# A change to a kernel

A Trainium2 kernel in Tile. Each change is traced through the code before it is run; then its result is given, and at the end why.

## The inputs

The reference program's inputs, by name, type and shape:

~~~text
x: float32 [4, 512, 256]
ctx_1024: float32 [4, 512, 256]
g_xattn: float32 [2]
g_ffn: float32 [2]
L0_xattn_wq: float32 [256, 256]
L0_xattn_bq: float32 [256]
L0_xattn_wk: float32 [256, 256]
L0_xattn_bk: float32 [256]
L0_xattn_wv: float32 [256, 256]
L0_xattn_bv: float32 [256]
L0_xattn_wo: float32 [256, 256]
L0_xattn_bo: float32 [256]
L0_xattn_pos_bias: float32 [512, 512]
L0_xattn_gamma: float32 [256]
L0_xattn_beta: float32 [256]
L0_xattn_w1: float32 [256, 1024]
L0_xattn_b1: float32 [1024]
L0_xattn_w2: float32 [1024, 256]
L0_xattn_b2: float32 [256]
L0_ffn_w_router: float32 [8, 256]
L0_ffn_w1_stack: float32 [8, 256, 256]
L0_ffn_w2_stack: float32 [8, 256, 256]
L0_ffn_ws1: float32 [512, 256]
L0_ffn_ws2: float32 [256, 512]
L1_xattn_Wq: float32 [256, 256]
L1_xattn_Wk: float32 [256, 256]
L1_xattn_Wv: float32 [256, 256]
L1_xattn_gru_wih: float32 [768, 256]
L1_xattn_gru_whh: float32 [768, 256]
L1_xattn_gru_bih: float32 [768]
L1_xattn_gru_bhh: float32 [768]
L1_xattn_slot_norm_w: float32 [256]
L1_xattn_input_norm_w: float32 [256]
L1_ffn_router_w: float32 [8, 256]
L1_ffn_gate_w: float32 [8, 256, 512]
L1_ffn_gate_b: float32 [8, 512]
L1_ffn_up_w: float32 [8, 256, 512]
L1_ffn_up_b: float32 [8, 512]
L1_ffn_down_w: float32 [8, 512, 256]
L1_ffn_down_b: float32 [8, 256]
~~~

## The kernel

This version passes the check below. Parts that the changes do not touch are left out, as marked.

~~~python
from contextlib import ExitStack
import concourse.bass as bass
import concourse.tile as tile
from concourse import mybir
from concourse.masks import make_identity
from concourse._compat import with_exitstack
FP = mybir.dt.float32
AF = mybir.ActivationFunctionType
ALU = mybir.AluOpType
AX = mybir.AxisListType
P = 128
B, T, D = 4, 512, 256
NT = T // P
ND = D // P
H = 1024
NH = H // P
E = 8
FS = 512
FF = 512
# ... lines 20 to 25 stand in the diff
    "bq": 2, "bk": 2, "b1": NH, "snw": 2, "inw": 2, "bih": 6, "bhh": 6,
    "gate_b": E * NFF, "up_b": E * NFF,
}
COL_AT = {}
_at = 0
for _k, _n in COL_VECS.items():
    COL_AT[_k] = _at
    _at += _n
COL_W = _at
@with_exitstack
def flamingo_kernel(
    ctx: ExitStack, tc: tile.TileContext,
    x, cx, rows, cols, wqkvo, pos_bias, w1, w2,
    router0, w1_stack, w2_stack, ws1, ws2,
    wqkv1, wih, whh,
    router1, gate_w, up_w, down_w, down_b, out,
):
# ... lines 43 to 49 stand in the diff
    ps_tok = ctx.enter_context(tc.tile_pool(name="ps_tok", bufs=2, space=PSUM))
    def mm_tile():
        return ps_mm.tile([P, T], FP, tag="mm", name="mm")
    def tr_tile():
        return ps_tr.tile([P, T], FP, tag="tr", name="tr")
    def tok_tile():
        return ps_tok.tile([P, 2, D], FP, tag="tok", name="tok")
    def chunked(w):
        return w.rearrange("(n p) f -> p n f", p=P)
    def load_w(name, *parts):
        n = sum(w.shape[0] // P for w in parts)
        f = parts[0].shape[1]
        t = wst.tile([P, n, f], FP, tag="w", name=name)
        at = 0
        for w in parts:
            k = w.shape[0] // P
            nc.sync.dma_start(out=t[:, at : at + k, :], in_=chunked(w))
            at += k
        return t
    xs, cs = [], []
    for b in range(B):
        xt = const.tile([P, NT, D], FP, tag=f"x{b}", name=f"x{b}")
        ct = const.tile([P, NT, D], FP, tag=f"c{b}", name=f"c{b}")
        xs.append(xt)
        cs.append(ct)
    def load_tokens(b):
        nc.sync.dma_start(out=xs[b], in_=chunked(x[b]))
        nc.sync.dma_start(out=cs[b], in_=chunked(cx[b]))
    load_tokens(0)
    row_t = const.tile([P, ROW_W], FP, tag="rows", name="row_t")
    nc.scalar.dma_start(out=row_t, in_=rows.partition_broadcast(P))
    col_t = const.tile([P, COL_W], FP, tag="cols", name="col_t")
    nc.scalar.dma_start(out=col_t, in_=cols)
    ident = const.tile([P, P], FP, tag="ident", name="ident")
    make_identity(nc, ident)
    ones = const.tile([P, P], FP, tag="ones", name="ones")
    nc.gpsimd.memset(ones, 1.0)
    mhalf = const.tile([P, NT], FP, tag="mhalf", name="mhalf")
    nc.gpsimd.memset(mhalf, -0.5)
    rev = const.tile([P, E], FP, tag="rev", name="rev")
    for e in range(E):
        nc.gpsimd.memset(rev[:, e : e + 1], float(E - e))
    def row(name):
        i = ROW_VECS.index(name) * D
        return row_t[:, i : i + D]
    def row_b(name, n=NT):
        return row(name).unsqueeze(1).to_broadcast([P, n, D])
    def col(name, i):
        j = COL_AT[name] + i
        return col_t[:, j : j + 1]
    tg = const.tile([P, 4], FP, tag="tg", name="tg")
    nc.scalar.activation(tg, row_t[:, ROW_W - 4 :], AF.Tanh)
    nbq = const.tile([P, ND], FP, tag="nbq", name="nbq")
    nc.vector.tensor_scalar(
        nbq, col_t[:, COL_AT["bq"] : COL_AT["bq"] + ND], -1.0, None, ALU.mult
    )
    brz = const.tile([P, 4], FP, tag="brz", name="brz")
    nc.vector.tensor_tensor(
# ... lines 108 to 113 stand in the diff
    wqkv1_t = const.tile([P, 3 * ND, D], FP, tag="wqkv1", name="wqkv1_t")
    flip = [0]
    def evac(dst, src):
        flip[0] ^= 1
        if flip[0]:
            nc.scalar.copy(dst, src)
        else:
            nc.vector.tensor_copy(dst, src)
    def rsqrt4(dst, src, mul, eps):
        ve = small.tile([P, NT], FP, tag="ve", name="ve")
        nc.vector.tensor_scalar(ve, src, mul, eps, ALU.mult, ALU.add)
        nc.gpsimd.tensor_tensor(dst, ve, mhalf, ALU.pow)
    def layernorm(dst, src):
        st = small.tile([P, NT, 6], FP, tag="st", name="st")
        mv = small.tile([P, NT, 2], FP, tag="mv", name="mv")
        for i in range(NT):
            nc.vector.bn_stats(st[:, i, :], src[:, i, :])
            nc.vector.bn_aggr(mv[:, i, :], st[:, i, :])
        rs = small.tile([P, NT], FP, tag="rs", name="rs")
        rsqrt4(rs, mv[:, :, 1], 1.0, 1e-5)
        for i in range(NT):
            nc.vector.tensor_scalar(
                dst[:, i, :], src[:, i, :], mv[:, i, 0:1], rs[:, i : i + 1],
                ALU.subtract, ALU.mult,
            )
    def transpose_tokens(dst, src):
        for c in range(ND):
            tp = tr_tile()
            for i in range(NT):
                nc.tensor.transpose(
                    tp[:, i * P : (i + 1) * P], src[:, i, c * P : (c + 1) * P], ident
                )
            evac(dst[:, c, :], tp)
    def project(acc, pairs):
        for k, (lhsT, rhs) in enumerate(pairs):
            nc.tensor.matmul(acc, lhsT, rhs, start=(k == 0), stop=(k == len(pairs) - 1))
    def feat(w, at, c):
# ... lines 151 to 206 stand in the diff
        wqkvo_t = ap.tile([P, 4 * ND, D], FP, tag="wqkvo", name="wqkvo_t")
        nc.sync.dma_start(out=wqkvo_t, in_=chunked(wqkvo))
        for b in range(1, B):
            load_tokens(b)
        ewT = ap.tile([P, NT, T], FP, tag="ewT", name="ewT")
        pw = ap.tile([P, NT, T], FP, tag="h1T", name="pw", bufs=2)
        nc.scalar.dma_start(out=pw, in_=chunked(pos_bias))
        w1_t = load_w("w1_t", w1)
        w2_t = load_w("w2_t", w2)
        ws_t = load_w("ws_t", ws1)
        ws2_t = load_w("ws2_t", ws2)
        nc.sync.dma_start(out=rw0, in_=chunked(router0))
        def window():
            nc.gpsimd.affine_select(
                out=pw, in_=pw, compare_op=ALU.is_ge, fill=0.0,
                base=WIN - 1, channel_multiplier=1, pattern=[[P, NT], [-1, T]],
            )
            nc.gpsimd.affine_select(
                out=pw, in_=pw, compare_op=ALU.is_ge, fill=0.0,
                base=WIN - 1, channel_multiplier=-1, pattern=[[-P, NT], [1, T]],
            )
            nm = small.tile([P, NT], FP, tag="nm", name="nm")
            nc.vector.tensor_reduce(nm, pw, AX.X, ALU.max, negate=True)
            for i in range(NT):
                nc.scalar.activation(pw[:, i, :], pw[:, i, :], AF.Exp, bias=nm[:, i : i + 1])
            for j in range(NT):
                tp = tr_tile()
                for i in range(NT):
                    nc.tensor.transpose(
                        tp[:, i * P : (i + 1) * P], pw[:, i, j * P : (j + 1) * P], ident
                    )
                evac(ewT[:, j, :], tp)
        def wq(c, o):
            return feat(wqkvo_t, c, o)
        def wk(c, o):
            return feat(wqkvo_t, ND + c, o)
# ... lines 243 to 247 left out
        def a1(b):
            emb = ap.tile([P, NT, D], FP, tag="emb", name="emb", bufs=3)
            layernorm(emb, xs[b])
            nc.gpsimd.tensor_tensor(emb, emb, cs[b], ALU.add)
# ... lines 252 to 254 left out
            for o in range(ND):
                kp = mm_tile()
                project(kp, [(wk(c, o), embT[:, c, :]) for c in range(ND)])
                mk = small.tile([P, 1], FP, tag="mk", name="mk")
                nc.vector.tensor_reduce(mk, kp, AX.X, ALU.max)
                nc.vector.tensor_tensor(mk, mk, col("bk", o), ALU.add)
                nb = small.tile([P, 1], FP, tag="nb", name="nb")
                nc.vector.tensor_tensor(nb, col("bk", o), mk, ALU.subtract)
                nc.scalar.activation(ekT[:, o, :], kp, AF.Exp, bias=nb)
            enq = ap2.tile([P, ND, T], FP, tag="enq", name="enq")
            for o in range(ND):
                qp = mm_tile()
                project(qp, [(wq(c, o), embT[:, c, :]) for c in range(ND)])
                nc.scalar.activation(enq[:, o, :], qp, AF.Exp, bias=nbq[:, o : o + 1], scale=-1.0)
            ek = ap2.tile([P, NT, D], FP, tag="ek", name="ek")
            ekv = ap2.tile([P, NT, D], FP, tag="ekv", name="ekv")
            for g in range(NT // 2):
                two = slice(2 * g, 2 * g + 2)
                vp = tok_tile()
                for k in range(2):
                    project(
                        vp[:, k, :],
                        [(tokens(embT, c, 2 * g + k), wv(c)) for c in range(ND)],
                    )
                nc.vector.tensor_tensor(ekv[:, two, :], vp, row_b("bv", 2), ALU.add)
                tp = tr_tile()
# ... lines 281 to 290 left out
        def a2(b):
            emb, ek, ekv, enq = A[b]
            yT = ap.tile([P, ND, T], FP, tag="yT", name="yT")
            for o in range(ND):
                dp = mm_tile()
                project(dp, [(feat(ek, j, o), ewT[:, j, :]) for j in range(NT)])
                npm = mm_tile()
                project(npm, [(feat(ekv, j, o), ewT[:, j, :]) for j in range(NT)])
                t1 = ap2.tile([P, T], FP, tag="t1", name="t1")
                nc.vector.scalar_tensor_tensor(t1, enq[:, o, :], 1.0, dp, ALU.add, ALU.mult)
                nc.vector.reciprocal(t1, t1)
                nc.vector.tensor_tensor(yT[:, o, :], npm, t1, ALU.mult)
            for g in range(NT // 2):
                op = tok_tile()
                for k in range(2):
                    project(
                        op[:, k, :],
                        [(tokens(yT, c, 2 * g + k), wo(c)) for c in range(ND)],
                    )
                two = slice(2 * g, 2 * g + 2)
                nc.vector.tensor_tensor(emb[:, two, :], op, emb[:, two, :], ALU.add)
            layernorm(emb, emb)
            nc.gpsimd.tensor_tensor(emb, emb, row_b("gamma"), ALU.mult)
            nc.gpsimd.tensor_tensor(emb, emb, row_b("beta"), ALU.add)
            aT = ap2.tile([P, ND, T], FP, tag="aT", name="aT")
            transpose_tokens(aT, emb)
            nc.gpsimd.tensor_tensor(emb, emb, row_b("b2"), ALU.add)
            A[b] = [emb, aT]
        def a3(b):
            emb, aT = A.pop(b)
            halves = []
            for hh in range(2):
                h1T = ap.tile([P, NH // 2, T], FP, tag="h1T", name="h1T", bufs=2)
                halves.append(h1T)
                for f in range(NH // 2):
                    fc = hh * (NH // 2) + f
                    hp = mm_tile()
                    project(hp, [(feat(w1_t, c, fc), aT[:, c, :]) for c in range(ND)])
                    nc.scalar.activation(h1T[:, f, :], hp, AF.Relu, bias=col("b1", fc))
            for g in range(NT // 2):
                fp = tok_tile()
                for k in range(2):
                    project(
                        fp[:, k, :],
                        [
                            (tokens(halves[fc // 4], fc % 4, 2 * g + k), w2_t[:, fc, :])
                            for fc in range(NH)
                        ],
                    )
                two = slice(2 * g, 2 * g + 2)
                nc.vector.tensor_tensor(emb[:, two, :], fp, emb[:, two, :], ALU.add)
            layernorm(emb, emb)
            nc.gpsimd.tensor_tensor(emb, emb, row_b("gamma"), ALU.mult)
            nc.gpsimd.tensor_tensor(emb, emb, row_b("beta"), ALU.add)
            nc.vector.scalar_tensor_tensor(
                xs[b], emb, tg[:, 0:1], xs[b], ALU.mult, ALU.add
            )
        window()
        for s in range(B + 2):
            if s < B:
                a1(s)
            if 0 <= s - 1 < B:
# ... lines 353 to 363 stand in the diff
    with tc.tile_pool(name="b1", bufs=1) as bp1, tc.tile_pool(name="b2", bufs=2) as bp2:
        def relu2(dst, hp):
# ... lines 366 to 381 stand in the diff
                project(hp, [(feat(ws_t, c, f), xnT[:, c, :]) for c in range(ND)])
                relu2(hs[:, f, :], hp)
            for g in range(NT // 2):
                op = tok_tile()
                for k in range(2):
                    project(
                        op[:, k, :],
# ... lines 389 to 423 stand in the diff
        cp = st_c.enter_context(tc.tile_pool(name="c1", bufs=1))
        cp2 = st_c.enter_context(tc.tile_pool(name="c2", bufs=2))
        scale = float(D) ** -0.5
        hTs, kTs = [], []
        def c0(b):
            sq = cp2.tile([P, D], FP, tag="sqt", name="sqt")
            ss = small.tile([P, NT], FP, tag="ss", name="ss")
            for i in range(NT):
                nc.scalar.activation(sq, cs[b][:, i, :], AF.Square, accum_out=ss[:, i : i + 1])
            rs = small.tile([P, NT], FP, tag="rs", name="rs")
            rsqrt4(rs, ss, 1.0 / D, 1e-6)
            for i in range(NT):
                nc.vector.tensor_scalar(
                    cs[b][:, i, :], cs[b][:, i, :], rs[:, i : i + 1], None, ALU.mult
                )
            pT = cp.tile([P, ND, T], FP, tag="pT", name="pT")
            for c in range(ND):
                tp = tr_tile()
                for i in range(NT):
                    nc.tensor.transpose(
                        tp[:, i * P : (i + 1) * P], cs[b][:, i, c * P : (c + 1) * P], ident
                    )
                nc.vector.tensor_scalar(pT[:, c, :], tp, col("inw", c), None, ALU.mult)
            kT = cp.tile([P, ND, T], FP, tag=f"kT{b}", name=f"kT{b}")
            for o in range(ND):
                kp = mm_tile()
                project(kp, [(feat(wqkv1_t, ND + c, o), pT[:, c, :]) for c in range(ND)])
                evac(kT[:, o, :], kp)
            for g in range(NT // 2):
                vp = tok_tile()
                for k in range(2):
                    project(
                        vp[:, k, :],
                        [
                            (tokens(pT, c, 2 * g + k), wqkv1_t[:, 2 * ND + c, :])
# ... lines 459 to 461 left out
                evac(cs[b][:, 2 * g : 2 * g + 2, :], vp)
            kTs.append(kT)
        def c0s(b):
            s0 = cp.tile([P, NT, D], FP, tag="u", name="s0")
            layernorm(s0, xs[b])
            hT = cp.tile([P, ND, T], FP, tag=f"hT{b}", name=f"hT{b}")
            transpose_tokens(hT, s0)
            hTs.append(hT)
        C = {}
        def c1(b):
# ... lines 472 to 474 left out
            sp = tok_tile().rearrange("p a b -> p (a b)")[:, :NT]
            for i in range(NT):
                project(
                    sp[:, i : i + 1], [(tokens(sq, c, i), ones[:, 0:1]) for c in range(ND)]
                )
            rs = small.tile([P, NT], FP, tag="rs", name="rs")
            rsqrt4(rs, sp, 1.0 / D, 1e-6)
            dg = cp2.tile([P, NT, P], FP, tag="dg", name="dg")
            bp = tr_tile()
            for i in range(NT):
                nc.vector.tensor_scalar(dg[:, i, :], ident, rs[:, i : i + 1], None, ALU.mult)
# ... lines 486 to 498 left out
            ex = cp2.tile([P, NT, T], FP, tag="ex", name="ex")
            vs = cp2.tile([P, NT, D + 1], FP, tag="vs", name="vs")
            for j in range(NT):
# ... lines 502 to 511 left out
                nc.vector.tensor_scalar(
                    vs[:, j, 0:D], v[:, j, :], vs[:, j, D : D + 1], None, ALU.mult
                )
            u = cp.tile([P, NT, D], FP, tag="u", name="u")
            for i in range(NT):
                up = tok_tile().rearrange("p a b -> p (a b)")[:, : D + 1]
                project(up, [(tokens(ex, j, i), vs[:, j, :]) for j in range(NT)])
                rd = small.tile([P, 1], FP, tag="rd", name="rd")
                nc.vector.tensor_scalar(rd, up[:, D : D + 1], 1e-6, None, ALU.add)
                nc.vector.reciprocal(rd, rd)
                nc.vector.tensor_scalar(u[:, i, :], up[:, 0:D], rd, None, ALU.mult)
# ... lines 523 to 525 left out
        def c2(b, last):
            hT, uT = hTs[b], C.pop(b)
# ... lines 528 to 530 left out
            for g in range(4):
                gp = mm_tile()
                project(gp, [(feat(w, c, g), a) for w, c, a in xg + hg])
                nc.scalar.activation(rz[:, g, :], gp, AF.Sigmoid, bias=brz[:, g : g + 1])
            news = []
            for o in range(ND):
                hp = mm_tile()
                project(hp, [(feat(w, c, 4 + o), a) for w, c, a in hg])
                xp = mm_tile()
                project(xp, [(feat(w, c, 4 + o), a) for w, c, a in xg])
                n = cp2.tile([P, T], FP, tag="n", name="n")
                nc.vector.scalar_tensor_tensor(
                    n, hp, col("bhh", 4 + o), rz[:, o, :], ALU.add, ALU.mult
                )
                nc.vector.tensor_tensor(n, xp, n, ALU.add)
                nc.scalar.activation(n, n, AF.Tanh, bias=col("bih", 4 + o))
                news.append(n)
            for o in range(ND):
                h, n, z = hT[:, o, :], news[o], rz[:, 2 + o, :]
                nc.gpsimd.tensor_tensor(h, h, n, ALU.subtract)
                nc.gpsimd.tensor_tensor(h, h, z, ALU.mult)
                nc.vector.tensor_tensor(h, h, n, ALU.add)
            if last:
                for g in range(NT // 2):
                    tp = tr_tile()
                    for k in range(2):
                        for c in range(ND):
                            nc.tensor.transpose(
                                tp[:, k * D + c * P : k * D + (c + 1) * P],
                                tokens(hT, c, 2 * g + k), ident,
                            )
                    dst = xs[b][:, 2 * g : 2 * g + 2, :].rearrange("p a b -> p (a b)")
                    nc.vector.scalar_tensor_tensor(
                        dst, tp, tg[:, 1:2], dst, ALU.mult, ALU.add
                    )
        for b in range(B):
            c0(b)
        for b in range(B):
            c0s(b)
        steps = [(it, b) for it in range(ITERS) for b in range(B)]
        for s in range(len(steps) + 1):
            if s < len(steps):
                c1(steps[s][1])
# ... lines 574 to 600 stand in the diff
            for g in range(NT // 2):
                op = tok_tile()
                for k in range(2):
                    i = 2 * g + k
                    nc.tensor.matmul(
# ... lines 606 to 661 stand in the diff
    from concourse.bass_utils import run_bass_kernel_spmd
    a = {k: np.asarray(v) for k, v in inputs.items()}
    x0 = {k[len("L0_xattn_") :]: v for k, v in a.items() if k.startswith("L0_xattn_")}
    x1 = {k[len("L1_xattn_") :]: v for k, v in a.items() if k.startswith("L1_xattn_")}
    def chunks(v):
        return v.reshape(-1, P).T
    col_src = {
        "bq": x0["bq"], "bk": x0["bk"], "b1": x0["b1"],
        "snw": x1["slot_norm_w"], "inw": x1["input_norm_w"],
        "bih": x1["gru_bih"], "bhh": x1["gru_bhh"],
        "gate_b": a["L1_ffn_gate_b"], "up_b": a["L1_ffn_up_b"],
    }
    arrays = {
        "x": a["x"],
        "cx": a["ctx_1024"],
        "rows": np.concatenate([x0[n] for n in ROW_VECS] + [a["g_xattn"], a["g_ffn"]]),
        "cols": np.concatenate([chunks(col_src[n]) for n in COL_VECS], axis=1),
        "wqkvo": np.concatenate([x0[n] for n in ("wq", "wk", "wv", "wo")], axis=0),
# ... lines 680 to 683 left out
        "w1_stack": a["L0_ffn_w1_stack"].transpose(0, 2, 1).reshape(E * D, D),
        "w2_stack": a["L0_ffn_w2_stack"].transpose(0, 2, 1).reshape(E * D, D),
        "ws1": a["L0_ffn_ws1"].T,
        "ws2": a["L0_ffn_ws2"].T,
        "wqkv1": np.concatenate([x1[n].T for n in ("Wq", "Wk", "Wv")], axis=0),
# ... lines 689 to 691 left out
        "gate_w": a["L1_ffn_gate_w"],
        "up_w": a["L1_ffn_up_w"],
        "down_w": a["L1_ffn_down_w"],
# ... lines 695 to 698 left out
    args = [
        nc.dram_tensor(k, v.shape, mybir.dt.from_np(v.dtype), kind="ExternalInput").ap()
        for k, v in arrays.items()
    ]
    args.append(nc.dram_tensor("out", (B, T, D), FP, kind="ExternalOutput").ap())
# ... lines 704 to 707 left out
~~~

## The check

Each version is built for the chip and then run in the instruction-level simulator with its race detector on. The run must end, and the outputs must be finite and agree with the reference within bounds. A version can fail by a data race, a semaphore race, a deadlock, NaN or inf, wrong values, a read of memory that it has not written, or a refusal by the build. The simulator fills memory that was never written with NaN and refuses most reads of bytes that still belong to an earlier tile. Tile gives a tile its slot at its first write; tiles of one tag take their slots in the order in which the code first writes them, while other ready work may be reordered; a deadlock over slots is found when the kernel is built.

## Change 1, to the kernel above

~~~diff
--- before.py
+++ after.py
@@ -20,6 +20,13 @@
 NFF = FF // P
 WIN = 64
 ITERS = 3
+N = B * T
+BLK = 256
+KB = BLK // P
+CAP = N
+NBLK = (2 * N - E) // BLK + E
+ROWS = E * CAP + BLK
+I32 = mybir.dt.int32
 ROW_VECS = ["bv", "bo", "gamma", "beta", "b2"]
 ROW_W = len(ROW_VECS) * D + 4
 COL_VECS = {
@@ -43,7 +50,7 @@
     nc = tc.nc
     PSUM = bass.MemoryType.PSUM
     const = ctx.enter_context(tc.tile_pool(name="const", bufs=1))
-    wst = ctx.enter_context(tc.tile_pool(name="wst", bufs=6))
+    wst = ctx.enter_context(tc.tile_pool(name="wst", bufs=5))
     small = ctx.enter_context(tc.tile_pool(name="small", bufs=4))
     ps_mm = ctx.enter_context(tc.tile_pool(name="ps_mm", bufs=4, space=PSUM))
     ps_tr = ctx.enter_context(tc.tile_pool(name="ps_tr", bufs=2, space=PSUM))
@@ -108,6 +115,28 @@
         brz, col_t[:, COL_AT["bih"] : COL_AT["bih"] + 4],
         col_t[:, COL_AT["bhh"] : COL_AT["bhh"] + 4], ALU.add,
     )
+    tri = const.tile([P, P], FP, tag="tri", name="tri")
+    nc.gpsimd.memset(tri, 1.0)
+    nc.gpsimd.affine_select(
+        out=tri, in_=tri, compare_op=ALU.is_gt, fill=0.0,
+        base=0, channel_multiplier=-1, pattern=[[1, P]],
+    )
+    def iota(name, pattern, shape):
+        t = const.tile(shape, FP, tag=name, name=name)
+        nc.gpsimd.iota(t, pattern, channel_multiplier=0, allow_small_or_imprecise_dtypes=True)
+        return t
+    region = iota("region", [[CAP, E]], [P, E])
+    full = iota("full", [[0, E], [BLK, E]], [P, E, E])
+    slot = iota("slot", [[1, NBLK], [0, E]], [P, NBLK, E])
+    upto = const.tile([P, E, E], FP, tag="upto", name="upto")
+    nc.gpsimd.memset(upto, 1.0)
+    nc.gpsimd.affine_select(
+        out=upto, in_=upto, compare_op=ALU.is_ge, fill=0.0,
+        base=0, channel_multiplier=0, pattern=[[1, E], [-1, E]],
+    )
+    dram = ctx.enter_context(tc.tile_pool(name="dram", bufs=1, space=bass.MemoryType.DRAM))
+    sorted_x = dram.tile([ROWS, D], FP, tag="sorted_x", name="sorted_x")
+    sorted_y = dram.tile([ROWS, D], FP, tag="sorted_y", name="sorted_y")
     rw0 = const.tile([P, ND, E], FP, tag="rw0", name="rw0")
     rw1 = const.tile([P, ND, E], FP, tag="rw1", name="rw1")
     db = const.tile([E, D], FP, tag="db", name="db")
@@ -151,56 +180,202 @@
         return w[:, at, c * P : (c + 1) * P]
     def tokens(aT, c, i):
         return aT[:, c, i * P : (i + 1) * P]
-    def route(xnT, rw, norm_eps):
-        lp = tok_tile().rearrange("p a b -> p (a b)")[:, : NT * E]
-        for i in range(NT):
-            project(
-                lp[:, i * E : (i + 1) * E],
-                [(tokens(xnT, c, i), rw[:, c, :]) for c in range(ND)],
-            )
-        shape = [P, NT, E]
-        def s8(tag):
-            return small.tile(shape, FP, tag=tag, name=tag, bufs=2)
-        def s1(tag):
-            return small.tile([P, NT], FP, tag=tag, name=tag, bufs=2)
-        def bc(a):
-            return a.unsqueeze(2).to_broadcast(shape)
-        def pick(src, mx, tag):
-            cand = s8(tag + "c")
-            nc.vector.tensor_tensor(cand, src, bc(mx), ALU.is_equal)
+    class Experts:
+        def __init__(self, name, rw, norm_eps):
+            self.name, self.rw, self.norm_eps = name, rw, norm_eps
+            self.xs, self.ys = sorted_x, sorted_y
+            self.base = const.tile([P, E], FP, tag=f"{name}base", name=f"{name}base")
+            nc.vector.tensor_copy(self.base, region)
+            self.at, self.w, self.hots = [], [], []
+        def route(self, xn, xnT):
+            lp = tok_tile().rearrange("p a b -> p (a b)")[:, : NT * E]
+            for i in range(NT):
+                project(
+                    lp[:, i * E : (i + 1) * E],
+                    [(tokens(xnT, c, i), self.rw[:, c, :]) for c in range(ND)],
+                )
+            shape = [P, NT, E]
+            def s8(tag):
+                return small.tile(shape, FP, tag=tag, name=tag, bufs=2)
+            def s1(tag):
+                return small.tile([P, NT], FP, tag=tag, name=tag, bufs=2)
+            def bc(a):
+                return a.unsqueeze(2).to_broadcast(shape)
+            def pick(hot, src, mx, tag):
+                cand = s8(tag + "c")
+                nc.vector.tensor_tensor(cand, src, bc(mx), ALU.is_equal)
+                nc.vector.tensor_tensor(
+                    cand, cand, rev.unsqueeze(1).to_broadcast(shape), ALU.mult
+                )
+                best = s1(tag + "b")
+                nc.vector.tensor_reduce(best, cand, AX.X, ALU.max)
+                nc.vector.tensor_tensor(hot, cand, bc(best), ALU.is_equal)
+            lg = s8("lg")
+            nc.vector.tensor_copy(lg.rearrange("p a b -> p (a b)"), lp)
+            m1 = s1("m1")
+            nc.vector.tensor_reduce(m1, lg, AX.X, ALU.max)
+            hots = const.tile(
+                [P, 2, NT, E], FP, tag=f"hots{len(self.at)}", name=f"hots{len(self.at)}"
+            )
+            pick(hots[:, 0], lg, m1, "p1")
+            rest = s8("rest")
+            nc.vector.scalar_tensor_tensor(rest, hots[:, 0], -3.0e38, lg, ALU.mult, ALU.add)
+            m2 = s1("m2")
+            nc.vector.tensor_reduce(m2, rest, AX.X, ALU.max)
+            pick(hots[:, 1], rest, m2, "p2")
+            both = small.tile([P, NT + 1, E], FP, tag="both", name="both", bufs=2)
+            nc.gpsimd.memset(both[:, NT, :], 0.0)
+            nc.vector.tensor_tensor(both[:, :NT, :], hots[:, 0], hots[:, 1], ALU.add)
+            pp = tok_tile().rearrange("p a b -> p (a b)")[:, : (NT + 1) * E]
+            flat = both.rearrange("p a b -> p (a b)")
+            nc.tensor.matmul(pp, tri, flat, start=True, stop=False)
+            for i in range(1, NT + 1):
+                nc.tensor.matmul(
+                    pp[:, i * E :], ones, flat[:, : (NT + 1 - i) * E],
+                    start=False, stop=(i == NT),
+                )
+            rows_at = small.tile([P, NT + 1, E], FP, tag="rows_at", name="rows_at", bufs=2)
             nc.vector.tensor_tensor(
-                cand, cand, rev.unsqueeze(1).to_broadcast(shape), ALU.mult
-            )
-            best = s1(tag + "b")
-            nc.vector.tensor_reduce(best, cand, AX.X, ALU.max)
-            hot = s8(tag + "h")
-            nc.vector.tensor_tensor(hot, cand, bc(best), ALU.is_equal)
-            return hot
-        lg = s8("lg")
-        nc.vector.tensor_copy(lg.rearrange("p a b -> p (a b)"), lp)
-        m1 = s1("m1")
-        nc.vector.tensor_reduce(m1, lg, AX.X, ALU.max)
-        ex = s8("ex")
-        nc.vector.tensor_tensor(ex, lg, bc(m1), ALU.subtract)
-        nc.scalar.activation(ex, ex, AF.Exp)
-        hot1 = pick(lg, m1, "p1")
-        rest = s8("rest")
-        nc.vector.scalar_tensor_tensor(rest, hot1, -3.0e38, lg, ALU.mult, ALU.add)
-        m2 = s1("m2")
-        nc.vector.tensor_reduce(m2, rest, AX.X, ALU.max)
-        hot2 = pick(rest, m2, "p2")
-        nc.vector.tensor_tensor(hot1, hot1, hot2, ALU.add)
-        nc.vector.tensor_tensor(hot1, hot1, ex, ALU.mult)
-        den = s1("den")
-        nc.vector.tensor_reduce(den, hot1, AX.X, ALU.add)
-        if norm_eps:
-            total = s1("total")
-            nc.vector.tensor_reduce(total, ex, AX.X, ALU.add)
-            nc.vector.scalar_tensor_tensor(den, total, norm_eps, den, ALU.mult, ALU.add)
-        nc.vector.reciprocal(den, den)
-        wt = small.tile(shape, FP, tag="wt", name="wt", bufs=5)
-        nc.vector.tensor_tensor(wt, hot1, bc(den), ALU.mult)
-        return wt
+                rows_at, pp.rearrange("p (a b) -> p a b", b=E),
+                self.base.unsqueeze(1).to_broadcast([P, NT + 1, E]), ALU.add,
+            )
+            nc.vector.tensor_copy(self.base, rows_at[:, NT, :])
+            mine = small.tile([P, 2, NT, E], FP, tag="mine", name="mine", bufs=2)
+            for k in range(2):
+                nc.vector.tensor_tensor(
+                    mine[:, k], hots[:, k], rows_at[:, :NT, :], ALU.mult
+                )
+            at = const.tile(
+                [P, 2 * NT], I32, tag=f"at{len(self.at)}", name=f"at{len(self.at)}"
+            )
+            row = small.tile([P, 2 * NT], FP, tag="row", name="row", bufs=2)
+            nc.vector.tensor_reduce(
+                row, mine.rearrange("p k a b -> p (k a) b"), AX.X, ALU.add
+            )
+            nc.vector.tensor_copy(at, row)
+            for i in range(NT):
+                for k in range(2):
+                    q = k * NT + i
+                    ins = nc.gpsimd.indirect_dma_start(
+                        out=self.xs[:, :],
+                        out_offset=bass.IndirectOffsetOnAxis(ap=at[:, q : q + 1], axis=0),
+                        in_=xn[:, i, :], in_offset=None,
+                    )
+                    tc.declare_no_dep(
+                        ins.ins, group=self.name, reason="rows of other tokens"
+                    )
+                    tc.add_to_no_dep_group(self.name, ins.ins)
+            self.at.append(at)
+            e2 = s1("e2")
+            nc.vector.tensor_tensor(e2, m2, m1, ALU.subtract)
+            nc.scalar.activation(e2, e2, AF.Exp)
+            den = s1("den")
+            nc.vector.tensor_scalar(den, e2, 1.0, None, ALU.add)
+            if self.norm_eps:
+                ex = s8("ex")
+                nc.vector.tensor_tensor(ex, lg, bc(m1), ALU.subtract)
+                nc.scalar.activation(ex, ex, AF.Exp)
+                total = s1("total")
+                nc.vector.tensor_reduce(total, ex, AX.X, ALU.add)
+                nc.vector.scalar_tensor_tensor(
+                    den, total, self.norm_eps, den, ALU.mult, ALU.add
+                )
+            w = const.tile(
+                [P, 2, NT], FP, tag=f"w{len(self.w)}", name=f"w{len(self.w)}"
+            )
+            nc.vector.reciprocal(w[:, 0, :], den)
+            nc.vector.tensor_tensor(w[:, 1, :], e2, w[:, 0, :], ALU.mult)
+            self.w.append(w)
+            self.hots.append(hots)
+        def blocks(self):
+            n = small.tile([P, E], FP, tag="n", name="n")
+            nc.vector.tensor_tensor(n, self.base, region, ALU.subtract)
+            def s88(name):
+                return small.tile([P, E, E], FP, tag="s88", name=name)
+            def s23(name):
+                return small.tile([P, NBLK, E], FP, tag="s23", name=name, bufs=2)
+            def row23(name):
+                return small.tile([P, NBLK], FP, tag=name, name=name, bufs=1)
+            more = s88("more")
+            nc.vector.tensor_tensor(
+                more, n.unsqueeze(2).to_broadcast([P, E, E]), full, ALU.is_gt
+            )
+            count = small.tile([P, E], FP, tag="count", name="count")
+            nc.vector.tensor_reduce(count, more, AX.X, ALU.add)
+            before = s88("before")
+            nc.vector.tensor_tensor(
+                before, count.unsqueeze(1).to_broadcast([P, E, E]), upto, ALU.mult
+            )
+            ends = small.tile([P, E], FP, tag="ends", name="ends")
+            nc.vector.tensor_reduce(ends, before, AX.X, ALU.add)
+            past = s23("past")
+            nc.vector.tensor_tensor(
+                past, slot, ends.unsqueeze(1).to_broadcast([P, NBLK, E]), ALU.is_ge
+            )
+            who = row23("who")
+            nc.vector.tensor_reduce(who, past, AX.X, ALU.add)
+            gone = s23("gone")
+            nc.vector.tensor_tensor(
+                gone, past, count.unsqueeze(1).to_broadcast([P, NBLK, E]), ALU.mult
+            )
+            start = row23("start")
+            nc.vector.tensor_reduce(start, gone, AX.X, ALU.add)
+            nc.vector.tensor_tensor(start, slot[:, :, 0], start, ALU.subtract)
+            nc.vector.tensor_scalar(start, start, float(BLK), None, ALU.mult)
+            nc.vector.scalar_tensor_tensor(start, who, float(CAP), start, ALU.mult, ALU.add)
+            tab = const.tile([P, 2, NBLK], I32, tag="tab", name="tab")
+            nc.vector.tensor_scalar(tab[:, 0, :], who, float(E - 1), None, ALU.min)
+            nc.vector.tensor_scalar(tab[:, 1, :], start, float(ROWS - BLK), None, ALU.min)
+            self.tab = tab
+        def block(self, s):
+            sp = [mybir.EngineType.SP]
+            why = "a sum of eight zeros and ones, bounded by min"
+            e = nc.values_load(
+                self.tab[0:1, 0, s : s + 1], engines=sp, min_val=0, max_val=E - 1,
+                skip_runtime_bounds_check_because=why,
+            )
+            at = nc.values_load(
+                self.tab[0:1, 1, s : s + 1], engines=sp, min_val=0, max_val=ROWS - BLK,
+                skip_runtime_bounds_check_because="a region's start, bounded by min",
+            )
+            return e, at
+        def rows(self, t, at):
+            return t[bass.ds(at, BLK), :].rearrange("(p k) d -> p k d", k=KB)
+        def load(self, pool, at):
+            xb = pool.tile([P, KB, D], FP, tag="xb", name="xb")
+            nc.sync.dma_start(out=xb, in_=self.rows(self.xs, at))
+            tp = tr_tile()
+            for c in range(ND):
+                for k in range(KB):
+                    at_c = c * BLK + k * P
+                    nc.tensor.transpose(
+                        tp[:, at_c : at_c + P], xb[:, k, c * P : (c + 1) * P], ident
+                    )
+            xT = pool.tile([P, ND, BLK], FP, tag="xT", name="xT")
+            evac(xT.rearrange("p c t -> p (c t)"), tp)
+            return xT
+        def store(self, pool, at, op):
+            yb = pool.tile([P, KB, D], FP, tag="yb", name="yb")
+            evac(yb, op)
+            nc.sync.dma_start(out=self.rows(self.ys, at), in_=yb)
+        def gather(self, pool, b, i, k):
+            y = pool.tile([P, D], FP, tag=f"got{k}", name=f"got{k}")
+            q = k * NT + i
+            nc.gpsimd.indirect_dma_start(
+                out=y, out_offset=None, in_=self.ys[:, :],
+                in_offset=bass.IndirectOffsetOnAxis(ap=self.at[b][:, q : q + 1], axis=0),
+            )
+            return y
+        def combine(self, pool, acc, b):
+            for i in range(NT):
+                for k in range(2):
+                    y = self.gather(pool, b, i, k)
+                    nc.vector.scalar_tensor_tensor(
+                        acc[:, i, :], y, self.w[b][:, k, i : i + 1], acc[:, i, :],
+                        ALU.mult, ALU.add,
+                    )
+    moe0 = Experts("moe0", rw0, 0.0)
+    moe1 = Experts("moe1", rw1, 1e-9)
     with ExitStack() as st_a:
         ap = st_a.enter_context(tc.tile_pool(name="a1", bufs=1))
         ap2 = st_a.enter_context(tc.tile_pool(name="a2", bufs=2))
@@ -353,11 +528,6 @@
                 a2(s - 1)
             if 0 <= s - 2 < B:
                 a3(s - 2)
-    rows_half = (E // 2) * D
-    w1s = [load_w("w1s0", w1_stack[0:rows_half, :])]
-    w2s = [load_w("w2s0", w2_stack[0:rows_half, :])]
-    w1s.append(load_w("w1s1", w1_stack[rows_half : 2 * rows_half, :]))
-    w2s.append(load_w("w2s1", w2_stack[rows_half : 2 * rows_half, :]))
     nc.sync.dma_start(out=wqkv1_t, in_=chunked(wqkv1))
     nc.sync.dma_start(out=rw1, in_=chunked(router1))
     nc.sync.dma_start(out=db, in_=down_b)
@@ -366,16 +536,17 @@
             r = bp2.tile([P, T], FP, tag="relu", name="relu")
             nc.scalar.activation(r, hp, AF.Relu)
             nc.vector.tensor_tensor(dst, hp, r, ALU.mult)
-        Bst = {}
+        xnTs, accs = [], []
         def b1(b):
             xn = bp2.tile([P, NT, D], FP, tag="xn", name="xn")
             layernorm(xn, xs[b])
-            xnT = bp2.tile([P, ND, T], FP, tag="xnT", name="xnT")
+            xnT = bp1.tile([P, ND, T], FP, tag=f"xnT{b}", name=f"xnT{b}")
             transpose_tokens(xnT, xn)
-            Bst[b] = (xnT, route(xnT, rw0, 0.0))
-        def b2(b):
-            xnT, wt = Bst.pop(b)
-            acc = bp2.tile([P, NT, D], FP, tag="acc", name="acc")
+            moe0.route(xn, xnT)
+            xnTs.append(xnT)
+        def shared(b):
+            xnT = xnTs[b]
+            acc = bp1.tile([P, NT, D], FP, tag=f"acc{b}", name=f"acc{b}")
             hs = bp2.tile([P, FS // P, T], FP, tag="hs", name="hs")
             for f in range(FS // P):
                 hp = mm_tile()
@@ -389,35 +560,41 @@
                         [(tokens(hs, f, 2 * g + k), ws2_t[:, f, :]) for f in range(FS // P)],
                     )
                 nc.scalar.copy(acc[:, 2 * g : 2 * g + 2, :], op)
-            for e in range(E):
-                wa, wb, at = w1s[e // 4], w2s[e // 4], (e % 4) * ND
-                he = bp2.tile([P, ND, T], FP, tag="he", name="he")
-                for f in range(ND):
-                    hp = mm_tile()
-                    project(hp, [(feat(wa, at + c, f), xnT[:, c, :]) for c in range(ND)])
-                    relu2(he[:, f, :], hp)
-                for g in range(NT // 2):
-                    op = tok_tile()
-                    for k in range(2):
-                        i = 2 * g + k
-                        project(
-                            op[:, k, :],
-                            [(tokens(he, f, i), wb[:, at + f, :]) for f in range(ND)],
-                        )
-                    for k in range(2):
-                        i = 2 * g + k
-                        nc.vector.scalar_tensor_tensor(
-                            acc[:, i, :], op[:, k, :], wt[:, i, e : e + 1], acc[:, i, :],
-                            ALU.mult, ALU.add,
-                        )
+            accs.append(acc)
+        def expert0(s):
+            e, at = moe0.block(s)
+            w = wst.tile([P, 2 * ND, D], FP, tag="w", name="w0")
+            for h, src in enumerate((w1_stack, w2_stack)):
+                nc.sync.dma_start(
+                    out=w[:, h * ND : (h + 1) * ND, :],
+                    in_=chunked(src[bass.ds(e * D, D), :]),
+                )
+            xT = moe0.load(bp2, at)
+            he = bp2.tile([P, ND, BLK], FP, tag="he", name="he")
+            hp = mm_tile().rearrange("p (f t) -> p f t", f=ND)
+            for f in range(ND):
+                project(hp[:, f, :], [(feat(w, c, f), xT[:, c, :]) for c in range(ND)])
+            relu2(he.rearrange("p f t -> p (f t)"), hp.rearrange("p f t -> p (f t)"))
+            op = tok_tile()
+            for k in range(KB):
+                project(
+                    op[:, k, :], [(tokens(he, f, k), w[:, ND + f, :]) for f in range(ND)]
+                )
+            moe0.store(bp2, at, op)
+        def finish0(b):
+            moe0.combine(bp2, accs[b], b)
             nc.vector.scalar_tensor_tensor(
-                xs[b], acc, tg[:, 2:3], xs[b], ALU.mult, ALU.add
-            )
-        for s in range(B + 1):
-            if s < B:
-                b1(s)
-            if s >= 1:
-                b2(s - 1)
+                xs[b], accs[b], tg[:, 2:3], xs[b], ALU.mult, ALU.add
+            )
+        for b in range(B):
+            b1(b)
+        moe0.blocks()
+        for b in range(B):
+            shared(b)
+        for s in range(NBLK):
+            expert0(s)
+        for b in range(B):
+            finish0(b)
     wih_t = load_w("wih_t", wih)
     whh_t = load_w("whh_t", whh)
     with ExitStack() as st_c:
@@ -574,27 +751,30 @@
             if s >= 1:
                 it, b = steps[s - 1]
                 c2(b, it == ITERS - 1)
-    def load_expert(e):
-        w = load_w("gu", gate_w[e], up_w[e])
-        if e % 2 == 0:
-            downs[e // 2] = load_w("down", down_w[e], down_w[e + 1])
-        return w
-    downs, gu = {}, {}
-    gu[0] = load_expert(0)
-    gu[1] = load_expert(1)
     with ExitStack() as st_d:
         dp1 = st_d.enter_context(tc.tile_pool(name="d1", bufs=1))
         dp2 = st_d.enter_context(tc.tile_pool(name="d2", bufs=2))
-        xnTs, wts, accs = [], [], []
+        accs1 = []
+        gate_r = gate_w.rearrange("e d f -> (e d) f")
+        up_r = up_w.rearrange("e d f -> (e d) f")
+        down_r = down_w.rearrange("e f d -> (e f) d")
         def d0(b):
             xn = dp2.tile([P, NT, D], FP, tag="xn", name="xn")
             layernorm(xn, xs[b])
-            xnT = dp1.tile([P, ND, T], FP, tag=f"xnT{b}", name=f"xnT{b}")
+            xnT = dp2.tile([P, ND, T], FP, tag="xnT", name="xnT")
             transpose_tokens(xnT, xn)
-            wt = route(xnT, rw1, 1e-9)
+            moe1.route(xn, xnT)
+            hots, w = moe1.hots[b], moe1.w[b]
+            wt = dp2.tile([P, 2, NT, E], FP, tag="wt", name="wt")
+            for k in range(2):
+                nc.vector.tensor_tensor(
+                    wt[:, k], hots[:, k],
+                    w[:, k, :].unsqueeze(2).to_broadcast([P, NT, E]), ALU.mult,
+                )
+            nc.vector.tensor_tensor(wt[:, 0], wt[:, 0], wt[:, 1], ALU.add)
             tp = tr_tile()
             for i in range(NT):
-                nc.tensor.transpose(tp[:E, i * P : (i + 1) * P], wt[:, i, :], ident)
+                nc.tensor.transpose(tp[:E, i * P : (i + 1) * P], wt[:, 0, i, :], ident)
             wT = dp2.tile([E, T], FP, tag="wT", name="wT")
             nc.scalar.copy(wT, tp[:E, :])
             acc = dp1.tile([P, NT, D], FP, tag=f"acc{b}", name=f"acc{b}")
@@ -606,56 +786,53 @@
                         op[:, k, :], wT[:, i * P : (i + 1) * P], db, start=True, stop=True
                     )
                 nc.scalar.copy(acc[:, 2 * g : 2 * g + 2, :], op)
-            xnTs.append(xnT)
-            wts.append(wt)
-            accs.append(acc)
-        D_h = {}
-        def d1(e, b):
-            xnT, w = xnTs[b], gu[e]
-            h = dp2.tile([P, NFF, T], FP, tag="h", name="h")
+            accs1.append(acc)
+        def expert1(s):
+            e, at = moe1.block(s)
+            gu = wst.tile([P, 2 * ND, FF], FP, tag="w", name="gu")
+            dn = dp2.tile([P, NFF, D], FP, tag="dn", name="dn", bufs=3)
+            bias = dp2.tile([P, 2, NFF], FP, tag="bias", name="bias", bufs=3)
+            for h, src in enumerate((gate_r, up_r)):
+                nc.sync.dma_start(
+                    out=gu[:, h * ND : (h + 1) * ND, :],
+                    in_=chunked(src[bass.ds(e * D, D), :]),
+                )
+            nc.sync.dma_start(out=dn, in_=chunked(down_r[bass.ds(e * FF, FF), :]))
+            for h, n in enumerate(("gate_b", "up_b")):
+                nc.sync.dma_start(
+                    out=bias[:, h, :], in_=cols[:, bass.ds(e * NFF + COL_AT[n], NFF)]
+                )
+            xT = moe1.load(dp2, at)
+            h = dp2.tile([P, NFF, BLK], FP, tag="h", name="h")
             for f in range(NFF):
-                gp = mm_tile()
-                project(gp, [(feat(w, c, f), xnT[:, c, :]) for c in range(ND)])
-                up = mm_tile()
-                project(up, [(feat(w, ND + c, f), xnT[:, c, :]) for c in range(ND)])
-                s = dp2.tile([P, T], FP, tag="s", name="s")
-                nc.scalar.activation(s, gp, AF.Silu, bias=col("gate_b", e * NFF + f))
+                hp = mm_tile().rearrange("p (h t) -> p h t", h=2)
+                for g in range(2):
+                    project(
+                        hp[:, g, :],
+                        [(feat(gu, g * ND + c, f), xT[:, c, :]) for c in range(ND)],
+                    )
+                sl = dp2.tile([P, BLK], FP, tag="s", name="s")
+                nc.scalar.activation(sl, hp[:, 0, :], AF.Silu, bias=bias[:, 0, f : f + 1])
                 nc.vector.scalar_tensor_tensor(
-                    h[:, f, :], up, col("up_b", e * NFF + f), s, ALU.add, ALU.mult
-                )
-            D_h[e, b] = h
-        def d2(e, b):
-            h, acc, wt = D_h.pop((e, b)), accs[b], wts[b]
-            wd, at = downs[e // 2], (e % 2) * NFF
-            for g in range(NT // 2):
-                op = tok_tile()
-                for k in range(2):
-                    project(
-                        op[:, k, :],
-                        [(tokens(h, f, 2 * g + k), wd[:, at + f, :]) for f in range(NFF)],
-                    )
-                for k in range(2):
-                    i = 2 * g + k
-                    nc.vector.scalar_tensor_tensor(
-                        acc[:, i, :], op[:, k, :], wt[:, i, e : e + 1], acc[:, i, :],
-                        ALU.mult, ALU.add,
-                    )
-            if e == E - 1:
-                nc.vector.scalar_tensor_tensor(
-                    xs[b], acc, tg[:, 3:4], xs[b], ALU.mult, ALU.add
-                )
-                nc.sync.dma_start(out=chunked(out[b]), in_=xs[b])
+                    h[:, f, :], hp[:, 1, :], bias[:, 1, f : f + 1], sl, ALU.add, ALU.mult
+                )
+            op = tok_tile()
+            for k in range(KB):
+                project(op[:, k, :], [(tokens(h, f, k), dn[:, f, :]) for f in range(NFF)])
+            moe1.store(dp2, at, op)
+        def finish1(b):
+            moe1.combine(dp2, accs1[b], b)
+            nc.vector.scalar_tensor_tensor(
+                xs[b], accs1[b], tg[:, 3:4], xs[b], ALU.mult, ALU.add
+            )
+            nc.sync.dma_start(out=chunked(out[b]), in_=xs[b])
         for b in range(B):
             d0(b)
-        steps = [(e, b) for e in range(E) for b in range(B)]
-        for s in range(len(steps) + 1):
-            if s < len(steps):
-                e, b = steps[s]
-                d1(e, b)
-                if b == 1 and 1 <= e and e + 1 < E:
-                    gu[e + 1] = load_expert(e + 1)
-            if s >= 1:
-                d2(*steps[s - 1])
+        moe1.blocks()
+        for s in range(NBLK):
+            expert1(s)
+        for b in range(B):
+            finish1(b)
 def kernel(**inputs):
     import numpy as np
     import concourse.bacc as bacc
~~~

### Trace

1. The diff, hunk by hunk.
- Constants: N = 2048, BLK = 256, KB = 2, CAP = 2048, NBLK = (4096 − 8)//256 + 8 = 23, ROWS = 8·2048 + 256 = 16640.
- `wst` (tag "w") goes from 6 slots to 5.
- New const tiles `tri`, `region`, `full`, `slot`, `upto`; DRAM tiles `sorted_x`, `sorted_y`, each [16640, 256].
- `route` becomes class `Experts`: `route` scatters tokens into `sorted_x`, `blocks` fills `tab`, `load` reads 256 rows of `sorted_x`, `store` writes 256 rows of `sorted_y`, `gather` and `combine` read them back. PSUM tags "tok", "tr".
- The four `w1s`/`w2s` loads into "w" go.
- Phase B: `xnT{b}` and `acc{b}` move to `bp1`; `expert0` runs per block with "w", "he", "mm", "tok".
- Phase D: `load_expert` goes; `d0` forms `wt` from `hots` and `w`; `expert1` uses "w", "dn", "bias", "h", "s"; `finish1` stores `out`.

2. Slots of "w". Phase A writes `w1_t`, `w2_t`, `ws_t`, `ws2_t`: four of five slots. `w1_t` and `w2_t` are last read in `a3(3)`, `ws_t` and `ws2_t` in `shared(3)`, all before `expert0(0)` in code order. Does a `w0` wait on something that needs it? Each `w0` is released by the matmuls of its own block, which need no later "w" tile. `wih_t` and `whh_t` then take two slots, and each `gu` is released inside its block. Five slots suffice. The slot size stays: `gu` is 4·512·4 = 8192 bytes, as is `w1_t` at 2·1024·4. The removed loads take only their own slot waits with them.

3. Other tags. `at{b}`, `w{b}`, `hots{b}` and `tab` have one slot each and are asked for again by `moe1`. Their last `moe0` readers are `finish0`, `route` and `expert0`, which precede `d0`. `past` and `gone` are live together in "s23" with `bufs=2`; `more` and `before` share four slots. No cycle forms.

4. The prefix count in `pp`. The first matmul has `start=True` over columns 0..39 and 128 partitions. For i = 1 the output is columns 8..39 with `flat[:, :32]`; for i = 4 it is columns 32..39 with `flat[:, :8]`. The Trainium skill, "PSUM — Partial Sum Buffer", states that a matmul without the first flag adds where the bit is set, and the first matmul set all 40 columns. `tri[p, j]` is 1 for j > p, so partition j receives the count of earlier partitions. Slot 4 gets 0 from the memset row plus the totals of tiles 0..3. `both[:, NT, :]` is written by `nc.gpsimd.memset` before its read. The counts are right, and `self.base` advances by the batch total.

5. Rows that the scatter writes. A token picks two different experts, because `rest` pushes the first pick to about −3e38. So n_e ≤ 2048 = CAP and the n_e sum to 4096. Expert e gets rows e·2048 .. e·2048 + n_e − 1, each once, so `declare_no_dep` covers disjoint rows only. Phase B writes exactly 4096 of the 16640 rows of `sorted_x`. Is there another writer? `dram.tile` is followed by no memset and no fill DMA, and the only `out=self.xs[:, :]` is the scatter. Rows 16384..16639 lie beyond the last region and have no writer at all.

6. The block table. `full[e, j]` = 256·j for j = 0..7, so `count` = ceil(n_e/256), and `ends` is its running sum. Take n_e = 500 for seven experts and 596 for the last: counts 2,…,2,3, `ends` = 2, 4, …, 14, 17.
- s = 0: `who` = 0, `start` = 0.
- s = 1: `who` = 0, `start` = 256, rows 256..511.
- s = 11: `who` = 5, `gone` sums to 10, `start` = 256 + 10240 = 10496.
- s = 17: `who` = 8, `start` = 16384, e = 7 after the min.
- s = 22: 5·256 + 16384 is cut to ROWS − BLK = 16384.
All reads stay in bounds: the largest is 16384 + 256 = 16640.

7. Does `load` read only written rows? The line is `nc.sync.dma_start(out=xb, in_=self.rows(self.xs, at))`, always 256 rows. At s = 1 above, rows 500..511 were never scattered. At s = 17..22 all 256 rows were never written. Can any routing avoid this? If every n_e is a multiple of 256, the counts sum to 16 and slots 16..22 read rows 16384..16639. Otherwise some expert ends in a partial block. Some `expert0(s)` therefore reads unwritten DRAM for every input and on every schedule.

8. What those bytes become. `sorted_x` is a fresh DRAM tile with no earlier owner, so the refusal for an earlier tile's bytes does not apply; the simulator's fill is NaN. The DMA carries NaN into `xb`, and `nc.tensor.transpose(..., xb[:, k, c * P : (c + 1) * P], ident)` takes it as a TensorE operand. NaN then stands in `tp`, `xT`, `hp`, `he`, `op` and `yb`. Does it reach `out`? Tokens lie on the free axis of `xT`, and the projections contract over features, so each bad token stays in its own column and its own row of `sorted_y`. `gather` reads only rows named in `at`. Whether the transpose spreads a NaN to other tokens is something the Trainium skill does not say. With a pure move the outputs stay finite, but NaN is still computed on the way, first in the earliest partial block of `expert0`.

9. Order on the DRAM tiles. Scatter, load, store and gather all go through Tile tiles, which are tracked. The no-dep group holds only scatters, so `moe1`'s scatters still depend on `moe0`'s loads. The spare slots all store to rows 16384..16639 of `sorted_y`; no exemption is declared for `store`, so those writes keep their dependency. In phase D `sorted_x` has the same unwritten tail, a repeat of step 7.

10. PSUM and operands. `hp` in `expert0` holds two groups in one bank, columns 0..255 and 256..511; the first is complete before the second `start=True`, which clears bits and not data. In `expert1` ScalarE reads `hp[:, 0, :]` and VectorE reads `hp[:, 1, :]`; the second takes `sl` as input, so it follows the first. `relu2` gets [P, 512], matching `r`. `rows_at` and the `h` update have one PSUM tensor input each. The new GpSimd work touches SBUF and DRAM only. The two `affine_select` calls follow memsets of the same partitions. `at` is converted from whole numbers below 2^24, which is exact. The dynamic offsets are loaded on SP and used only by `nc.sync` DMAs.

11. Space. `wst` gives back 8 KiB. New const and small tiles add roughly 6 KiB per partition. Phase B holds 32 KiB in `bp1` and about 44 KiB in `bp2`. Lines of phases A and C are left out, so the total cannot be formed.

12. Weighing. Slots, counts, bank use and ordering close. The one certain fault is the fixed 256-row `load` from `sorted_x`, whose padding and spare rows have no writer. It could be reported as a read of unwritten memory at the DMA, but by the stated rule such DRAM holds NaN and the copy goes through. The forecast is NaN turning up in `xb` and the TensorE results of `expert0`; a pass needs the NaN to stay unremarked in rows that `gather` skips.

Verdict before the run: it produces NaN or inf (chance of passing: 14 in 100).

### Result

The version produced NaN or inf.

~~~text
NonfiniteError: sorted_x_125 has 13568 nan elements, 20.703125%
~~~

## Trying a fix

Step 7 found it: `load` reads BLK = 256 rows of `sorted_x`, 65536 elements. The 13568 NaN elements, 20.703125 percent, are 53 rows of D = 256 without a writer. A repair must write every one of the 16640 rows before the first scatter.

~~~diff
--- before.py
+++ after.py
@@ -377,4 +377,11 @@
     moe0 = Experts("moe0", rw0, 0.0)
     moe1 = Experts("moe1", rw1, 1e-9)
+    with tc.tile_pool(name="zero", bufs=1) as zp:
+        zt = zp.tile([P, 10, D], FP, tag="zt", name="zt")
+        nc.gpsimd.memset(zt, 0.0)
+        for n in range(0, ROWS // P, 10):
+            nc.scalar.dma_start(
+                out=chunked(sorted_x[n * P : (n + 10) * P, :]), in_=zt
+            )
     with ExitStack() as st_a:
         ap = st_a.enter_context(tc.tile_pool(name="a1", bufs=1))
~~~

Thirteen DMAs of 1280 rows cover all 16640 rows, and the scatters, whose group excludes them, must follow. Spare rows then hold zeros in `moe0` and finite values in `moe1`. The 10 KiB tile is gone before phase A opens its pools. Risks are how the group exemption treats the fill's order against later scatters, and a finiteness check of all of `sorted_y` at `gather`, whose unstored rows the first error may have hidden. Chance of passing: 72 in 100.

The patched version passed the check.

The pass confirms that zeros in all 16640 rows of `sorted_x` cure the fault; the patched version was not run on a chip. "A repair must write every one" is too strong: only rows that a block reads need a fill, though routing picks them. Clearing `xb` after the DMA of `load` would come too late for this check, because the run stopped at the read of `sorted_x` itself. The feared check of `sorted_y` did not stop the run. Given up: thirteen extra DMAs, and phase A tiles that reuse the bytes of `zt` wait for them.

## Why change 1 failed

The rule comes from the simulator's NaN fill and the message: NaN in the float32 rows that a plain `dma_start` reads stops the run, whether or not it reaches `out`. The kernel before the change had no DRAM scratch tile; its experts read `xnT`, which holds a row for every token, so no padding rows existed.

On a chip the padding holds stale bytes and `gather` skips those rows, but whether the TensorE transpose keeps a stale NaN to its own token is not settled by the code or by these runs.

The trace in hindsight. Step 7 decided it, on step 5's count of 4096 written rows of 16640: "Some `expert0(s)` therefore reads unwritten DRAM". The counts of steps 1 and 6 recompute.

Step 8 is false at "The DMA carries NaN into `xb`", as is step 12 at "the copy goes through": the message names `sorted_x` itself, so the run stopped at the access to the DRAM tile, and the chain through `tp`, `xT` and `op` was not run. This settles step 12's doubts: the report is NaN, and it does not pass unremarked. Step 8's doubt on the transpose stays open.

Step 11 rested on left-out lines for its total, and its "about 44 KiB in `bp2`" is too low: the printed tiles `relu`, `xn`, `hs`, `xb`, `xT`, `he`, `yb`, `got0` and `got1` sum to 24 KiB, which is 48 KiB at `bufs=2`. Step 9's repeat in phase D is gone in the patched version, where the tail of `sorted_x` keeps the zeros.

To carry over. When a change scatters rows into a DRAM scratch tile by data-dependent indices and reads it back in fixed-size blocks, count written rows against read rows, including the last partial block of each region and the spare blocks, and look for a fill that covers the difference before the first read.
